# Moving three half-unit low-part subtractions of the weight stream from GpSimd into the VectorE per-edge peak loop

A Trainium2 kernel in raw Bass, reviewed for correctness before it was run.

## The reference

~~~python
import numpy as np
import jax
import jax.numpy as jnp
def _softmax(x, axis=-1):
    return jax.nn.softmax(x, axis=axis)
def _gelu(x):
    return jax.nn.gelu(x, approximate=True)
def _silu(x):
    return jax.nn.silu(x)
def _sigmoid(x):
    return jax.nn.sigmoid(x)
def _layernorm(x, axis=-1, eps=1e-05):
    m = jnp.mean(x, axis=axis, keepdims=True)
    v = jnp.var(x, axis=axis, keepdims=True)
    return (x - m) / jnp.sqrt(v + eps)
def _scatter_add(tgt, idx, src, axis=0):
    return tgt.at[idx].add(src)
def _segment_sum(src, seg, n):
    return jax.ops.segment_sum(src, seg, n)
kernel_name = 'mk_gnn_ffn_d1_gnn_r64_720781'
def setup_inputs(seed: int=0):
    np.random.seed(seed)
    _w = jnp.asarray
    def _rec_inputs():
        import jax
        import jax.numpy as jnp
        _gk = jax.random.key(seed)
        x = -0.0003929 + 0.9999 * jax.random.normal(jax.random.fold_in(_gk, 1), (256, 1024), jnp.float32)
        src = jax.random.randint(jax.random.fold_in(_gk, 2), (8192,), 0, 256, jnp.int32)
        dst = jnp.minimum((256 * jax.random.uniform(jax.random.fold_in(_gk, 3), (8192,)) ** 2.0).astype(jnp.int32), 16383)
        _o = jnp.argsort(dst, stable=True)
        src = src[_o]
        dst = dst[_o]
        return (x, src, dst)
    x, src, dst = _rec_inputs()
    def _L0_gnn_setup():
        import jax, jax.numpy as jnp
        import numpy as np
        NH, NO = (64, 192)
        N = NH + NO
        E_HH, E_OO, E_HO = (128, 640, 256)
        E = E_HH + E_OO + E_HO
        D = 1024
        key = jax.random.key(seed)
        ks = jax.random.split(key, 12)
        w = lambda k, s: jax.random.normal(k, s, jnp.float32) * 0.02
        return {'n_f': jax.random.normal(ks[0], (N, D), jnp.float32), 'W_hh': w(ks[1], (2 * D, D)), 'b_hh': jnp.zeros((D,), jnp.float32), 'W_oo': w(ks[2], (2 * D, D)), 'b_oo': jnp.zeros((D,), jnp.float32), 'W_ho': w(ks[3], (2 * D, D)), 'b_ho': jnp.zeros((D,), jnp.float32), 'W_a': w(ks[4], (D, 1)), 'b_a': jnp.zeros((1,), jnp.float32), 'W_hn': w(ks[5], (2 * D, D)), 'b_hn': jnp.zeros((D,), jnp.float32), 'W_on': w(ks[6], (2 * D, D)), 'b_on': jnp.zeros((D,), jnp.float32), 'edge_src': jax.random.randint(ks[7], (E,), 0, N, jnp.int32), 'edge_dst': jax.random.randint(ks[8], (E,), 0, N, jnp.int32)}
    _L0_gnn_all = _L0_gnn_setup()
    _L0_gnn_in = {k: v for k, v in _L0_gnn_all.items() if k in ('W_hh', 'b_hh', 'W_oo', 'b_oo', 'W_ho', 'b_ho', 'W_a', 'b_a', 'W_hn', 'b_hn', 'W_on', 'b_on')}
    del _L0_gnn_all
    def _L0_ffn_setup():
        import jax, jax.numpy as jnp
        import numpy as np
        TOP_K = 4
        key = jax.random.key(seed)
        ks = jax.random.split(key, 5)
        B, T, D = (2, 1024, 1024)
        P, PD = (256, 32)
        return {'x': jax.random.normal(ks[0], (B, T, D), dtype=jnp.float32), 'hasher_w': jax.random.normal(ks[1], (PD, D), dtype=jnp.float32) * 0.03, 'keys': jax.random.normal(ks[2], (P, PD), dtype=jnp.float32) * 0.1, 'values_down': jax.random.normal(ks[3], (P, D, PD), dtype=jnp.float32) * 0.01, 'values_up': jax.random.normal(ks[4], (P, PD, D), dtype=jnp.float32) * 0.01, 'scale': jnp.full((1,), 0.1, dtype=jnp.float32)}
    _L0_ffn_all = _L0_ffn_setup()
    _L0_ffn_in = {k: v for k, v in _L0_ffn_all.items() if k in ('hasher_w', 'keys', 'values_down', 'values_up', 'scale')}
    del _L0_ffn_all
    return {'x': x, 'src': src, 'dst': dst, 'L0_gnn_W_hh': _L0_gnn_in['W_hh'], 'L0_gnn_b_hh': _L0_gnn_in['b_hh'], 'L0_gnn_W_oo': _L0_gnn_in['W_oo'], 'L0_gnn_b_oo': _L0_gnn_in['b_oo'], 'L0_gnn_W_ho': _L0_gnn_in['W_ho'], 'L0_gnn_b_ho': _L0_gnn_in['b_ho'], 'L0_gnn_W_a': _L0_gnn_in['W_a'], 'L0_gnn_b_a': _L0_gnn_in['b_a'], 'L0_gnn_W_hn': _L0_gnn_in['W_hn'], 'L0_gnn_b_hn': _L0_gnn_in['b_hn'], 'L0_gnn_W_on': _L0_gnn_in['W_on'], 'L0_gnn_b_on': _L0_gnn_in['b_on'], 'L0_ffn_hasher_w': _L0_ffn_in['hasher_w'], 'L0_ffn_keys': _L0_ffn_in['keys'], 'L0_ffn_values_down': _L0_ffn_in['values_down'], 'L0_ffn_values_up': _L0_ffn_in['values_up'], 'L0_ffn_scale': _L0_ffn_in['scale']}
def reference(x, src, dst, L0_gnn_W_hh, L0_gnn_b_hh, L0_gnn_W_oo, L0_gnn_b_oo, L0_gnn_W_ho, L0_gnn_b_ho, L0_gnn_W_a, L0_gnn_b_a, L0_gnn_W_hn, L0_gnn_b_hn, L0_gnn_W_on, L0_gnn_b_on, L0_ffn_hasher_w, L0_ffn_keys, L0_ffn_values_down, L0_ffn_values_up, L0_ffn_scale):
    import jax
    import jax.numpy as jnp
    def _L0_gnn_ref(n_f, W_hh, b_hh, W_oo, b_oo, W_ho, b_ho, W_a, b_a, W_hn, b_hn, W_on, b_on, edge_src, edge_dst):
        import jax, jax.numpy as jnp
        import numpy as np
        NH, NO = (64, 192)
        N = NH + NO
        E_HH, E_OO, E_HO = (128, 640, 256)
        E = E_HH + E_OO + E_HO
        D = 1024
        feat = jnp.concatenate([n_f[edge_src], n_f[edge_dst]], axis=1)
        e_hh = jax.nn.relu(feat[:E_HH] @ W_hh + b_hh)
        e_oo = jax.nn.relu(feat[E_HH:E_HH + E_OO] @ W_oo + b_oo)
        e_ho = jax.nn.relu(feat[E_HH + E_OO:] @ W_ho + b_ho)
        e_f = jnp.concatenate([e_hh, e_oo, e_ho], axis=0)
        logit = (e_f @ W_a + b_a)[:, 0]
        m = jax.lax.stop_gradient(jax.ops.segment_max(logit, edge_dst, num_segments=N))
        ex = jnp.exp(logit - m[edge_dst])
        den = jax.ops.segment_sum(ex, edge_dst, num_segments=N)
        alpha = ex / den[edge_dst]
        z_f = jax.ops.segment_sum(alpha[:, None] * n_f[edge_src], edge_dst, num_segments=N)
        nf2 = jnp.concatenate([n_f, z_f], axis=1)
        h_new = jax.nn.relu(nf2[:NH] @ W_hn + b_hn)
        o_new = jax.nn.relu(nf2[NH:] @ W_on + b_on)
        return jnp.concatenate([h_new, o_new], axis=0)
    def _L0_ffn_ref(x, hasher_w, keys, values_down, values_up, scale):
        import jax, jax.numpy as jnp
        import numpy as np
        TOP_K = 4
        h = jnp.einsum('btd,pd->btp', x, hasher_w)
        sim = jnp.einsum('btp,np->btn', h, keys)
        vals, idx = jax.lax.top_k(sim, TOP_K)
        w = jax.nn.softmax(vals, axis=-1)
        out = jnp.zeros_like(x)
        for k in range(TOP_K):
            ik = idx[..., k]
            vd = values_down[ik]
            vu = values_up[ik]
            proj = jax.nn.silu(jnp.einsum('btd,btdp->btp', x, vd))
            o = jnp.einsum('btp,btpd->btd', proj, vu)
            out = out + o * w[..., k:k + 1]
        return x + out * scale
    x = x + _L0_gnn_ref(_layernorm(x, axis=-1), L0_gnn_W_hh, L0_gnn_b_hh, L0_gnn_W_oo, L0_gnn_b_oo, L0_gnn_W_ho, L0_gnn_b_ho, L0_gnn_W_a, L0_gnn_b_a, L0_gnn_W_hn, L0_gnn_b_hn, L0_gnn_W_on, L0_gnn_b_on, src, dst)
    x = x + _L0_ffn_ref(_layernorm(x, axis=-1)[None], L0_ffn_hasher_w, L0_ffn_keys, L0_ffn_values_down, L0_ffn_values_up, L0_ffn_scale)[0]
    return x
_drawn_inputs = setup_inputs
def setup_inputs(seed=0):
    import zlib
    import numpy as np
    out = dict(_drawn_inputs(seed))
    spreads = {'L0_gnn_b_hh': (0.0, 2.0),
     'L0_gnn_b_oo': (0.0, 2.0),
     'L0_gnn_b_ho': (0.0, 2.0),
     'L0_gnn_b_hn': (0.0, 0.1),
     'L0_gnn_b_on': (0.0, 0.1)}
    factors = {'L0_gnn_W_hh': 64.0,
     'L0_gnn_W_oo': 40.526,
     'L0_ffn_hasher_w': 8.0,
     'L0_ffn_keys': 8.0,
     'L0_ffn_values_down': 8.0,
     'L0_ffn_values_up': 8.0}
    for name, (base, spread) in spreads.items():
        noise = np.random.default_rng([zlib.crc32(name.encode()), seed]).standard_normal(out[name].shape)
        drawn = base * np.exp(spread * noise) if base else spread * noise
        out[name] = jnp.asarray(drawn.astype(out[name].dtype))
    for name, factor in factors.items():
        out[name] = (out[name] * factor).astype(out[name].dtype)
    return out
~~~

## The kernel before

This version passed the check below.

Parts that the change does not touch are left out, as marked.

~~~python
from contextlib import ExitStack
import concourse.bass as bass
from concourse import mybir
from concourse.alu_op_type import AluOpType as ALU
F32 = mybir.dt.float32
F32R = mybir.dt.float32r
BF16 = mybir.dt.bfloat16
F16 = mybir.dt.float16
I32 = mybir.dt.int32
U32 = mybir.dt.uint32
ACT = mybir.ActivationFunctionType
RMAX = bass.bass_isa.ReduceOp.max
P = 128
N = 256
NT = N // P
D = 1024
C = D // P
HALF = 512
NH = 64
PADN = N + 2 * NH
PADZ = N + NH
E = 8192
ET = E // P
FIRST_TILE = [0, 1, 6, ET]
BATCH = 2 * P
NB = E // BATCH
STACK_BASE = (64, 0, 128, 192)
STACK_HI = (0, 64, 0, 64)
SPANS = ((1,), (0,), (2,), (3,), (1, 0), (0, 2), (2, 3))
GROUP = 4
EG = ET // GROUP
OB = 8
HEAD_START = 4
POOL_TILES = 40
ACT_TILES = ET - POOL_TILES
ACT_HEAD = 8
XP = 256
PD = 32
TOPK = 4
GX = 16
NG = XP // GX
UNIT = 4096
WUNITS = 20
SLOT_W = WUNITS // 2
LAST = SLOT_W + NG
EPS = 1e-5
NEVER = -3.0e38
BLOCKS = GX * PD // P
def gnn_ffn(nc, x, src, dst, W_hh, b_hh, W_oo, b_oo, W_ho, b_ho, W_a, b_a, W_hn, b_hn, W_on, b_on,
            hasher_w, keys, values_down, values_up, scale, out):
    ctx = ExitStack()
    with ctx:
        def sb(name, shape, dt=F32, where=ctx):
            return where.enter_context(nc.sbuf_tensor(name, shape, dt))
        def sem(name):
            return ctx.enter_context(nc.semaphore(name))
        raw = sb("raw", [P, 2, UNIT])
        whi = sb("whi", [P, 2, UNIT], F32R)
        wlo = sb("wlo", [P, 2, UNIT], F32R)
        xt = sb("xt", [P, NT, D])
        wa_b = xt[:, 1, :]
        nf = sb("nf", [P, NT, D])
        nT_hi = sb("nT_hi", [P, C, PADN], F32R)
        nT_lo = sb("nT_lo", [P, C, PADN], F32R)
        iota = sb("iota", [P, N])
        iota16 = sb("iota16", [P, N], F16)
        node = sb("node", [P, 2])
        stack_neg = sb("stack_neg", [P, 4])
        spare = sb("spare", [P, 1])
        row_no = sb("row_no", [P, 1])
        ident = sb("ident", [P, P])
        sel = sb("sel", [5, 5, P], F32R)
        sel_ones = sb("sel_ones", [5, 1])
        bias_hi = sb("bias_hi", [5, D], F32R)
        bias_lo = sb("bias_lo", [5, D], F32R)
        segmax = sb("segmax", [P, N])
        segall = sb("segall", [P, N])
        logit = sb("logit", [P, ET])
        peak = sb("peak", [P, ET])
        ex = sb("ex", [P, ET])
        ex_16 = sb("ex_16", [P, ET], F16)
        ex_hi = sb("ex_hi", [P, ET])
        ex_lo = sb("ex_lo", [P, ET])
        idx_neg = sb("idx_neg", [P, 2, ET])
        idx_col = sb("idx_col", [P, 2, ET])
        scale_b = sb("scale_b", [P, 1])
        ba_b = sb("ba_b", [P, 1])
        stats = sb("stats", [P, NT, 2, 6])
        mv = sb("mv", [P, NT, 2])
        ln = sb("ln", [P, 5, NT])
        with ExitStack() as early:
            idx_rows = sb("idx_rows", [ET, 2, P], I32, early)
            idx_rowf = sb("idx_rowf", [ET, 2, P], F32, early)
            group_ends = sb("group_ends", [EG, 11], F32, early)
            bias = sb("bias", [5, D], F32, early)
        spans = sb("spans", [1, EG], I32)
        with ExitStack() as edge:
            tab_hi = sb("tab_hi", [P, NT, D], F32R, edge)
            tab_lo = sb("tab_lo", [P, NT, D], F32R, edge)
            tab_dst = sb("tab_dst", [P, 4, D], F32R, edge)
            onehot = sb("onehot", [P, 2, 6, BATCH], F32R, edge)
            node_gap = sb("node_gap", [P, 4, BATCH], F16, edge)
            idx_b = sb("idx_b", [P, 2, 2, BATCH], I32, edge)
            junk = sb("junk", [P, D], BF16, edge)
            pen = sb("pen", [P, N], F32, edge)
        group_rows = junk[0:EG, :].bitcast(I32)
        feat_hi = tab_dst[:, 0:2, :].rearrange("p a (c e) -> p (a c) e", e=P)
        feat_lo = tab_dst[:, 2:4, :].rearrange("p a (c e) -> p (a c) e", e=P)
# ... lines 109 to 112 left out
        keysT = sb("keysT", [PD, XP])
        with ExitStack() as late:
            pT = sb("pT", [P, NT, N], F32, late)
            rden = sb("rden", [P, N], F32, late)
            with ExitStack() as pairs:
                junk2 = sb("junk2", [P, 4, N], BF16, pairs)
                distance = sb("distance", [P, 4, N], F16, pairs)
# ... lines 120 to 138 left out
        ps = ctx.enter_context(nc.psum_tensor("ps", [P, 8 * HALF], F32))
# ... lines 140 to 180 left out
        segall_ready = sem("segall_ready")
        peak_done = sem("peak_done")
        diff_ready = sem("diff_ready")
        ex_ready = sem("ex_ready")
# ... lines 185 to 241 left out
        def _(sp):
# ... lines 243 to 249 left out
                if u == 16:
                    sp.wait_ge(seg_done, ET)
                    sp.dma_start(xt[:, 1, :], x_v[:, 1, :]).then_inc(x_again, 16)
                    sp.dma_start(hash_w[:], hasher_w).then_inc(hash_loaded, 16)
                    sp.dma_start(keys_n[:], keys.rearrange("(t p) w -> p t w", p=P)).then_inc(hash_loaded, 16)
                dst_ap = raw[:, s, :].rearrange("p (c n) -> p c n", c=4)
                sp.dma_start(dst_ap, unit_source[u]).then_inc(loaded[s], 16)
            sp.wait_ge(lo_ready[0], 2 * SLOT_W)
            sp.dma_start(raw_down, down_v[:, 0:GX, :]).then_inc(loaded[0], 16)
            with sp.Fori(0, NG - 1) as g:
                sp.wait_ge(lo_ready[0], 2 * g + 2 * (SLOT_W + 1))
                sp.dma_start(raw_down, down_v[:, bass.ds((g + 1) * GX, GX), :]).then_inc(loaded[0], 16)
                sp.wait_ge(lo_ready[1], 2 * g + 2 * SLOT_W)
                sp.dma_start(raw_up[1], up_v[:, bass.ds(g * BLOCKS, BLOCKS), :]).then_inc(loaded[1], 16)
            sp.wait_ge(lo_ready[0], 2 * LAST)
            sp.dma_start(raw_up[0], up_v[:, (NG - 1) * BLOCKS:NG * BLOCKS, :]).then_inc(loaded[0], 16)
            out_v = out.rearrange("(t p) n -> p t n", p=P)
            for n in range(2 * NT):
                t, cols = n // 2, slice((n % 2) * HALF, (n % 2 + 1) * HALF)
                sp.wait_ge(out_ready, n + 1)
                sp.dma_start(out_v[:, t, cols], xt[:, t, cols]).then_inc(stored, 16)
            sp.wait_ge(stored, 16 * 2 * NT)
        @block.gpsimd
        def _(pool):
            def load_batch(b, s):
                pool.dma_start(idx_b[:, s, 0, :], src[bass.ds(b * BATCH, BATCH)].partition_broadcast(P))\
                    .then_inc(batch_loaded[s], 16)
                pool.dma_start(idx_b[:, s, 1, :], dst[bass.ds(b * BATCH, BATCH)].partition_broadcast(P))\
                    .then_inc(batch_loaded[s], 16)
            load_batch(0, 0)
            load_batch(1, 1)
            made = [0]
            def constant(ins):
                made[0] += 1
                ins.then_inc(consts, 1)
                pool.wait_ge(consts, made[0])
            nc.gpsimd.memset(ident[:], 0.0).then_inc(pool_chain, 1)
            nc.gpsimd.memset(sel_ones[:], 1.0).then_inc(pool_chain, 1)
            pool.wait_ge(pool_chain, 2)
            constant(nc.gpsimd.affine_select(out=ident[:], in_=ident[:], compare_op=ALU.not_equal, fill=1.0,
                                             base=0, pattern=[[-1, P]], channel_multiplier=1))
            for col, part, base in ((0, 0, NH), (0, NH, 0), (1, 0, P), (1, NH, P + NH)):
                constant(nc.gpsimd.iota(node[part:part + NH, col:col + 1], pattern=[[0, 1]], base=base,
                                        channel_multiplier=1, allow_small_or_imprecise_dtypes=True))
            constant(nc.gpsimd.iota(row_no[:], pattern=[[0, 1]], base=0, channel_multiplier=1,
                                    allow_small_or_imprecise_dtypes=True))
            constant(nc.gpsimd.affine_select(out=sel[:], in_=sel_ones[:].unsqueeze(2).to_broadcast([5, 5, P]),
                                             compare_op=ALU.is_equal, fill=0.0, base=0, pattern=[[-1, 5], [0, P]],
                                             channel_multiplier=1))
            for T in (nT_hi, nT_lo):
                for at in (0, 3 * NH):
                    constant(nc.gpsimd.memset(T[:, :, at:at + NH].bitcast(F32), 0.0))
            constant(nc.gpsimd.iota(iota[:], pattern=[[1, N]], base=0, channel_multiplier=0,
                                    allow_small_or_imprecise_dtypes=True))
            constant(nc.gpsimd.tensor_copy(iota16[:], iota[:]))
            constant(nc.gpsimd.memset(segmax[:], NEVER))
            for q, base in enumerate(STACK_BASE):
                for part in (0, NH):
                    constant(nc.gpsimd.iota(stack_neg[part:part + NH, q:q + 1], pattern=[[0, 1]], base=-base,
                                            channel_multiplier=-1, allow_small_or_imprecise_dtypes=True))
            with pool.Fori(1, NB // 2) as i:
                for s in range(2):
                    pool.wait_ge(onehot_ready, 2 * i - 1 + s)
                    pool.wait_ge(onehot_dst, 2 * i - 1 + s)
                    load_batch(2 * i + s, s)
            def pool_lo(s, n, parts=(0, 1), down=False):
                for j in parts:
                    pool.wait_ge(hi_ready[s], 2 * n + j + 1)
                    nc.gpsimd.tensor_tensor(half(wlo, s, j, down), half(raw, s, j, down),
                                            half(whi, s, j, down).bitcast(F32), ALU.subtract)\
                        .then_inc(lo_ready[s], 1)
            pool_lo(1, 6)
            pool.wait_ge(seg_done, ET)
            nc.gpsimd.partition_all_reduce(segall[:], segmax[:], P, RMAX).then_inc(segall_ready, 1)
            for i in range(POOL_TILES):
                if i == HEAD_START:
                    pool_lo(0, 7)
                    pool_lo(1, 7, parts=(0,))
                nc.gpsimd.tensor_scalar(oh_src[:, ACT_TILES + i, :], iota16[:],
                                        idx_col[:, 0, ACT_TILES + i:ACT_TILES + i + 1], None,
                                        ALU.is_equal).then_inc(src_pool, 1)
            pool_lo(1, 7, parts=(1,))
            nc.gpsimd.memset(ones[:], 1.0).then_inc(pool_chain, 1)
            pool.wait_ge(paired, ET)
            nc.gpsimd.memset(zT_hi[:, :, NH:2 * NH].bitcast(F32), 0.0).then_inc(z_zeroed, 1)
            nc.gpsimd.memset(zT_lo[:, :, NH:2 * NH].bitcast(F32), 0.0).then_inc(z_zeroed, 1)
            pool_lo(0, SLOT_W, down=True)
            pool_lo(0, SLOT_W + 1, parts=(0,), down=True)
        @block.scalar
        def _(act):
            act.dma_start(group_rows, dst.rearrange("(g n) -> g n", g=EG)).then_inc(group_loaded, 16)
            act.dma_start(idx_rows[:, 0, :], src.rearrange("(t p) -> t p", p=P)).then_inc(idx_loaded, 16)
            act.dma_start(idx_rows[:, 1, :], dst.rearrange("(t p) -> t p", p=P)).then_inc(idx_loaded, 16)
            def root(k, first, last):
                act.wait_ge(var_ready, k)
                nc.scalar.activation(ln[:, 1, first:last], ln[:, 0, first:last], ACT.Sqrt).then_inc(root_ready, 1)
            def turn_hi(k):
                for t in range(NT):
                    act.wait_ge(turned, NT * k + t + 1)
                    for to, at, w in token_columns(k, t):
                        last = nc.scalar.activation(nT_hi[:, :, to:to + w], turned_cn[k][t][:, :, at:at + w], ACT.Copy)
                    last.then_inc(turned_hi, 1)
            def hi(s, n, first=False, down=False, other=False, parts=(0, 1)):
                act.wait_ge(loaded[s], 16 * n + 16)
                for j in parts:
                    if not first:
                        act.wait_ge(used[s], 2 * n + (0 if other else j - 1))
                    nc.scalar.activation(half(whi, s, j, down), half(raw, s, j, down), ACT.Copy)\
                        .then_inc(hi_ready[s], 1)
            root(1, 0, NT)
            for q, b in enumerate((b_hh, b_oo, b_ho, b_hn, b_on)):
                act.dma_start(bias[q:q + 1, :], b.rearrange("(a n) -> a n", a=1)).then_inc(small_loaded, 16)
            act.dma_start(scale_b[:], scale.partition_broadcast(P)).then_inc(small_loaded, 16)
            act.dma_start(ba_b[:], b_a.partition_broadcast(P)).then_inc(edge_loaded, 16)
            act.wait_ge(norm_ready, NT)
            act.dma_start(wa_b, W_a.rearrange("n a -> (n a)").partition_broadcast(P)).then_inc(edge_loaded, 16)
            hi(0, 0, first=True)
            act.wait_ge(small_loaded, 16 * 6)
            nc.scalar.activation(bias_hi[:], bias[:], ACT.Copy).then_inc(bias_ready, 1)
            for h in range(2):
                act.wait_ge(feat_done, h + 1)
                nc.scalar.activation(feat_hi[:, C * h:C * h + C, :].rearrange("p c e -> p (c e)"),
                                     bank(4 + 2 * h, 2), ACT.Copy).then_inc(feathi_ready, 1)
            hi(1, 0, first=True)
            turn_hi(0)
            hi(0, 1)
            hi(1, 1)
            hi(0, 2)
            def stack_onehot(b, s):
                for q in range(4):
                    nc.scalar.activation(node_gap[:, q, :], idx_b[:, s, 1, :], ACT.Abs,
                                         bias=stack_neg[:, q:q + 1]).then_inc(gap_ready, 1)
                for q in range(4):
                    act.wait_ge(gap_ready, 4 * b + (q + 1))
                    last = nc.scalar.activation(onehot[:, s, 2 + q, :], node_gap[:, q, :], ACT.Relu,
                                                bias=1.0, scale=-1.0)
                last.then_inc(onehot_dst, 1)
            act.wait_ge(consts, 22)
            for b in range(2):
                act.wait_ge(batch_loaded[b], 32)
                if b:
                    act.wait_ge(onehot_dst, b)
                stack_onehot(b, b)
            def table_hi(k, h):
                for t in range(NT):
                    if t == 0:
                        act.wait_ge(table_done, 2 * (k - 1) + h + 1)
                    else:
                        act.wait_ge(used[1], 4 * k + 2 * h + 2)
                    act.wait_ge(gathered, FIRST_TILE[k])
                    if h == 0:
                        nc.scalar.activation(tab_hi[:, t, :], bank(2 * t, 2), ACT.Copy).then_inc(tabhi_ready, 1)
                    else:
# ... lines 403 to 418 left out
            def next_onehots(it):
                for s in range(2):
# ... lines 421 to 423 left out
                    stack_onehot(2 * it + (s + 6), s)
            with act.Fori(0, 3) as it:
                next_onehots(it)
            hi(1, 6, parts=(0,))
            with act.Fori(3, 6) as it:
                next_onehots(it)
            hi(1, 6, parts=(1,))
            with act.Fori(6, ET // 4 - 3) as it:
                next_onehots(it)
            def measure(a, i, s):
# ... lines 434 to 445 left out
            act.wait_ge(seg_done, ET)
            with act.Fori(0, ACT_HEAD // 4) as m:
                source_rows(m)
            hi(0, 7)
            hi(1, 7)
            with act.Fori(ACT_HEAD // 4, ACT_TILES // 4 - 1) as m:
                source_rows(m)
            act.wait_ge(diff_ready, 1)
# ... lines 454 to 472 left out
            destination_rows(1, 1)
            with act.Fori(1, ET // OB // 2) as m:
                for b in range(2):
                    destination_rows(2 * m + b, b)
            hi(0, 8, parts=(0,))
            act.wait_ge(paired, ET)
            nc.scalar.activation(pT[:], bank(4, 2).rearrange("p (t n) -> p t n", t=NT)[:, :, 0:N], ACT.Copy)\
                .then_inc(pT_ready, 1)
            hi(0, 8, parts=(1,))
            act.wait_ge(z_ready, 1)
            nc.scalar.activation(zT_hi[:, :, 0:NH], high_cn[:, :, 0:NH], ACT.Copy)
# ... lines 484 to 501 left out
            def gT_hi_part(g, to=gT_hi):
                act.wait_ge(gT_done, g + 1)
                nc.scalar.activation(to[:].rearrange("p b n -> p (b n)"), t_cols, ACT.Copy)\
                    .then_inc(gThi_ready, 1)
            hi(0, SLOT_W + 1, down=True, parts=(0,))
            silu(0)
            hi(0, SLOT_W + 1, down=True, parts=(1,))
            hi(1, SLOT_W)
            with act.Fori(1, NG - 1) as g:
                gT_hi_part(g - 1)
                silu(g)
# ... lines 513 to 519 left out
        def _(dve):
            links = [0]
            def link(ins):
                links[0] += 1
                ins.then_inc(chain, 1)
                dve.wait_ge(chain, links[0])
            def lo(s, n, down=False, parts=(0, 1)):
                for j in parts:
                    dve.wait_ge(hi_ready[s], 2 * n + (j + 1))
                    nc.vector.tensor_tensor(half(wlo, s, j, down), half(raw, s, j, down),
# ... lines 530 to 586 left out
            nc.vector.tensor_copy(idx_rowf[:], idx_rows[:]).then_inc(idx_float, 1)
            lo(0, 0)
            dve.wait_ge(bias_ready, 1)
            nc.vector.tensor_tensor(bias_lo[:], bias[:], bias_hi[:].bitcast(F32), ALU.subtract).then_inc(bias_ready, 1)
            for h in range(2):
                dve.wait_ge(feathi_ready, h + 1)
                both = slice(C * h, C * h + C)
                nc.vector.tensor_tensor(feat_lo[:, both, :].rearrange("p c e -> p (c e)"), bank(4 + 2 * h, 2),
                                        feat_hi[:, both, :].rearrange("p c e -> p (c e)").bitcast(F32),
                                        ALU.subtract).then_inc(featlo_ready, 1)
            lo(1, 0)
            turn_lo(0)
            dve.wait_ge(smallT, 1)
# ... lines 600 to 602 left out
            nc.vector.tensor_copy(spans[:], bank(5)[0:1, 0:EG]).then_inc(small_ready, 1)
            lo(0, 1)
            lo(1, 1)
            lo(0, 2)
            def table_lo(k, h):
                for t in range(NT):
                    if h == 0:
                        dve.wait_ge(tabhi_ready, 6 * (k - 1) + t + 1)
                        nc.vector.tensor_tensor(tab_lo[:, t, :], bank(2 * t, 2), tab_hi[:, t, :].bitcast(F32),
                                                ALU.subtract).then_inc(tablo_ready, 1)
                    else:
                        for q in (2 * t, 2 * t + 1):
                            at = STACK_HI[q]
                            dve.wait_ge(tabhi_ready, 6 * (k - 1) + NT + q + 1)
                            nc.vector.tensor_tensor(tab_dst[NH - at:P - at, q, :], bank(4 + 2 * t, 2)[at:at + NH, :],
                                                    tab_dst[at:at + NH, q, :].bitcast(F32),
                                                    ALU.subtract).then_inc(tablo_ready, 1)
            def make_onehot(b, s, free=True):
                dve.wait_ge(batch_loaded[s], 32 * (b // 2 + 1))
                if free:
                    dve.wait_ge(gathered, 2 * b - 2)
                for j in range(NT):
                    last = nc.vector.tensor_scalar(onehot[:, s, j, :], idx_b[:, s, 0, :], node[:, j:j + 1], None,
                                                   ALU.is_equal)
                last.then_inc(onehot_ready, 1)
            def edge_tile(i, q):
                dve.wait_ge(gathered, i + 1)
                nc.vector.scalar_tensor_tensor(out=junk[:], in0=bank(2 * q, 2), scalar=0.0, in1=wa_b[:],
                                               op0=ALU.max, op1=ALU.mult,
                                               accum_out=logit[:, bass.ds(i, 1)]).then_inc(dot_done, 1)
                if not isinstance(i, int) or i:
                    dve.wait_ge(seg_done, i)
                nc.vector.tensor_scalar(pen[:], iota[:], idx_col[:, 1, bass.ds(i, 1)], NEVER,
                                        ALU.not_equal, ALU.mult).then_inc(pen_ready, 1)
                dve.wait_ge(pen_ready, i + 1)
                dve.wait_ge(dot_done, i + 1)
                nc.vector.scalar_tensor_tensor(out=segmax[:], in0=pen[:], scalar=logit[:, bass.ds(i, 1)],
                                               in1=segmax[:], op0=ALU.add, op1=ALU.max).then_inc(seg_done, 1)
            dve.wait_ge(consts, 14)
            make_onehot(0, 0, free=False)
            dve.wait_ge(feat_done, 2)
            make_onehot(1, 1, free=False)
            dve.wait_ge(small_ready, 1)
            dve.wait_ge(edge_loaded, 32)
            edge_tile(0, pair_of(0))
            for k in (1, 2):
                lo(1, 2 * k)
                lo(0, 2 * k + 1)
                table_lo(k, 0)
                lo(1, 2 * k + 1)
                lo(0, 2 * k + 2)
                table_lo(k, 1)
                for i in range(FIRST_TILE[k], min(FIRST_TILE[k + 1], 8)):
                    edge_tile(i, pair_of(i))
                    if i % 2 == 1:
                        make_onehot(i // 2 + 2, (i // 2) % 2)
            def loop_onehot(it, s):
                dve.wait_ge(batch_loaded[s], 32 * it + 128)
                dve.wait_ge(gathered, 4 * it + 2 * s + 10)
                for j in range(NT):
                    last = nc.vector.tensor_scalar(onehot[:, s, j, :], idx_b[:, s, 0, :], node[:, j:j + 1], None,
                                                   ALU.is_equal)
                last.then_inc(onehot_ready, 1)
            LOOPS = ET // 4 - 2
            with dve.Fori(0, LOOPS - 1) as it:
                for j in range(4):
                    edge_tile(4 * it + 8 + j, pair_of(8 + j))
                    if j % 2 == 1:
                        loop_onehot(it, j // 2)
            for i in range(ET - 4, ET):
                edge_tile(i, pair_of(i))
            dve.wait_ge(seg_done, ET)
            link(nc.vector.tensor_scalar(logit[:], logit[:], ba_b[:, 0:1], None, ALU.add))
            dve.wait_ge(segall_ready, 1)
            def edge_peak(i, s):
                nc.vector.scalar_tensor_tensor(out=junk2[:, s, :], in0=iota[:], scalar=idx_col[:, 1, bass.ds(i, 1)],
                                               in1=segall[:], op0=ALU.is_equal, op1=ALU.mult,
                                               accum_out=peak[:, bass.ds(i, 1)]).then_inc(peak_done, 1)
            for s in range(4):
                edge_peak(s, s)
            with dve.Fori(1, ET // 4) as i:
                for s in range(4):
                    dve.wait_ge(peak_done, 4 * i - 3 + s)
                    edge_peak(4 * i + s, s)
            dve.wait_ge(peak_done, ET)
            link(nc.vector.tensor_scalar(peak[:], peak[:], ba_b[:, 0:1], None, ALU.add))
            nc.vector.tensor_tensor(peak[:], logit[:], peak[:], ALU.subtract).then_inc(diff_ready, 1)
            dve.wait_ge(ex_ready, 2)
            link(nc.vector.tensor_copy(ex_hi[:], ex_16[:]))
            nc.vector.tensor_tensor(ex_lo[:], ex[:], ex_hi[:], ALU.subtract).then_inc(ex_split, 1)
            dve.wait_ge(ex_split, 1)
            def onehot_rows(i, s):
                for part, e in enumerate((ex_hi, ex_lo)):
                    last = nc.vector.tensor_scalar(oh_dst[:, s, part, :], iota16[:], idx_col[:, 1, bass.ds(i, 1)],
                                                   e[:, bass.ds(i, 1)], ALU.is_equal, ALU.mult)
                last.then_inc(oh_ready, 1)
            for s in range(OB - 1):
                onehot_rows(s, s)
            with dve.Fori(1, ET // OB) as i:
                for s in range(OB - 1):
                    dve.wait_ge(paired, OB * i + (s - OB + 1))
                    onehot_rows(OB * i + s, s)
            dve.wait_ge(den_ready, 1)
            link(nc.vector.tensor_scalar(rden[:], bank(6)[:, 0:N], 1e-30, None, ALU.max))
            link(nc.vector.reciprocal(rden[:], rden[:]))
            for t in range(NT):
                last = nc.vector.tensor_tensor(pT[:, t, :], pT[:, t, :], rden[:], ALU.mult)
            last.then_inc(pTn_ready, 1)
            dve.wait_ge(hash_turned, 1)
            nc.vector.tensor_copy(hashT[:].rearrange("p c w -> p (c w)"), bank(7)[:, 0:C * PD])
            nc.vector.tensor_copy(keysT[:], bank(7)[0:PD, XP:2 * XP]).then_inc(hash_ready, 1)
            lo(0, 8)
            dve.wait_ge(zhi_ready, 1)
            nc.vector.tensor_tensor(zT_lo[:, :, 0:NH], high_cn[:, :, 0:NH], zT_hi[:, :, 0:NH].bitcast(F32),
                                    ALU.subtract)
            nc.vector.tensor_tensor(zT_lo[:, :, 2 * NH:PADZ], high_cn[:, :, NH:N],
                                    zT_hi[:, :, 2 * NH:PADZ].bitcast(F32), ALU.subtract).then_inc(zlo_ready, 1)
            lo(1, 8)
            lo(0, 9)
            lo(1, 9)
            dve.wait_ge(x_again, 16)
            for t in range(NT):
                if t == 0:
                    dve.wait_ge(nodes_done, 1)
                else:
                    dve.wait_ge(used[1], 2 * SLOT_W)
                nc.vector.scalar_tensor_tensor(out=xt[:, t, :], in0=bank(2 * t, 2), scalar=0.0,
                                               in1=xt[:, t, :], op0=ALU.max, op1=ALU.add).then_inc(x2_ready, 1)
                dve.wait_ge(x2_ready, t + 1)
                layer_norm(2 + t, (t,))
            turn_lo(1)
            dve.wait_ge(hT_done, 1)
            nc.vector.tensor_copy(hT_sb[:], bank(1)[0:PD, 0:N]).then_inc(hT_copied, 1)
            dve.wait_ge(sim_done, 1)
            link(nc.vector.tensor_copy(sim[:], bank(2).rearrange("p (t n) -> p t n", t=NT)))
            for t in range(NT):
                last = nc.vector.max(top[:, t, :], sim[:, t, :])
            link(last)
            for t in range(NT):
                nc.vector.tensor_scalar(tope[:, t, TOPK:2 * TOPK], top[:, t, 0:TOPK], top[:, t, 0:1], None,
                                        ALU.subtract)
                last = nc.vector.max_index(topi[:, t, :], top[:, t, :], sim[:, t, :])
            last.then_inc(top_ready, 1)
            dve.wait_ge(top_ready, 1)
            link(nc.vector.tensor_copy(topf[:], topi[:]))
            dve.wait_ge(tope_ready, NT)
            link(nc.vector.reciprocal(tsum[:, :, 1], tsum[:, :, 0]))
            for t in range(NT):
                link(nc.vector.tensor_scalar(tope[:, t, 0:TOPK], tope[:, t, 0:TOPK], tsum[:, t, 1:2], None, ALU.mult))
                link(nc.vector.tensor_scalar(route[:, t, :], iota[:], topf[:, t, 0:1], tope[:, t, 0:1],
                                             ALU.is_equal, ALU.mult))
                for k in range(1, TOPK):
                    link(nc.vector.tensor_scalar(rtmp[:, t, :], iota[:], topf[:, t, k:k + 1], tope[:, t, k:k + 1],
                                                 ALU.is_equal, ALU.mult))
                    link(nc.vector.tensor_tensor(route[:, t, :], route[:, t, :], rtmp[:, t, :], ALU.add))
            def weigh(g):
                dve.wait_ge(silu_ready, g + 1)
                for t in range(NT):
                    w = route[:, t, bass.ds(g * GX, GX)].unsqueeze(2).to_broadcast([P, GX, PD])
# ... lines 762 to 770 left out
            dve.wait_ge(lo_ready[0], 2 * (SLOT_W + 1) + 1)
            lo(0, SLOT_W + 1, down=True, parts=(1,))
            for t in range(NT):
                nc.vector.tensor_tensor(xt[:, t, :], xt[:, t, :], nf[:, t, :], ALU.add)
            lo(1, SLOT_W)
            with dve.Fori(1, NG - 1) as g:
                gT_lo_part(g - 1)
                weigh(g)
                lo(0, g + (SLOT_W + 1), down=True)
                lo(1, g + SLOT_W)
            gT_lo_part(NG - 2)
            weigh(NG - 1)
            lo(0, LAST)
            gT_lo_part(NG - 1, gT_last_lo, gT_last_hi)
            for n in range(2 * NT):
# ... lines 786 to 790 left out
        def _(pe):
# ... lines 792 to 827 left out
            w_lo = [wlo[:, s, :].rearrange("p (c n) -> p c n", c=4) for s in range(2)]
            def gather(q, s, odd, stacks=(0, 1, 2, 3), first=None):
                edges = slice(odd * P, (odd + 1) * P)
                for t in range(NT):
                    if first is not None:
                        pe.wait_ge(tablo_ready, 6 * (first - 1) + t + 1)
                    for h in range(2):
                        for part, tab in enumerate((tab_hi, tab_lo)):
# ... lines 836 to 838 left out
                for n in stacks:
                    if first is not None:
                        pe.wait_ge(tablo_ready, 6 * (first - 1) + NT + n + 1)
                    for h in range(2):
                        last = nc.tensor.matmul(bank(2 * q + h), onehot[:, s, 2 + n, edges],
# ... lines 844 to 901 left out
            for k in (1, 2):
# ... lines 903 to 907 left out
                for i in range(FIRST_TILE[k], min(FIRST_TILE[k + 1], 2 * GROUP)):
                    pe.wait_ge(onehot_ready, i // 2 + 1)
                    pe.wait_ge(onehot_dst, i // 2 + 1)
                    if i >= 4:
                        pe.wait_ge(dot_done, i - 1 if i == FIRST_TILE[2] - 1 else i - 3)
                    gather(pair_of(i), (i // 2) % 2, i % 2, first=k if i == FIRST_TILE[k] else None)
            def gather_group(it, stacks):
                for j in range(GROUP):
# ... lines 916 to 918 left out
                    gather(pair_of(2 * GROUP + j), j // 2, j % 2, stacks)
            with pe.Fori(0, EG - 2) as it:
                span = pe.value_load(spans[0:1, bass.ds(it + 2, 1)], min_val=0, max_val=9)
                for number, stacks in enumerate(SPANS):
                    with pe.If(span == number):
                        gather_group(it, stacks)
                with pe.If(span >= len(SPANS)):
                    gather_group(it, (0, 1, 2, 3))
            pe.wait_ge(dot_done, ET)
            sel_cols = sel[:].rearrange("q b n -> q (b n)")
            for t, first in enumerate((3 * P + NH, 4 * P)):
                for g in range(2):
                    add_bias(bank(2 * t + g), sel_cols[:, first:first + P], g)
            def new_nodes(aT_hi, aT_lo, columns, u, first_kind, stop=False, parts=(0, 1)):
                s = u % 2
                tiles = tuple(enumerate(columns[:1] if first_kind else columns[1:]))
# ... lines 935 to 942 left out
                if stop:
                    for t, at in tiles:
                        for j in parts:
                            if t == 0:
                                pe.wait_ge(lo_ready[s], 2 * (u // 2) + j + 1)
# ... lines 948 to 952 left out
                    return
                for j in parts:
                    pe.wait_ge(lo_ready[s], 2 * (u // 2) + j + 1)
                    for t, at in tiles:
# ... lines 957 to 962 left out
            new_nodes(nT_hi, nT_lo, own, 14, False)
            new_nodes(nT_hi, nT_lo, own, 15, False, parts=(0,))
            def pair(m, s, start=False, stop=False):
                if s == OB - 1:
# ... lines 967 to 977 left out
            for s in range(OB):
                pair(0, s, start=s == 0)
            with pe.Fori(1, ACT_TILES // OB) as m:
                pe.wait_ge(src_act, OB * m + OB)
                for s in range(OB):
                    pair(m, s)
            with pe.Fori(ACT_TILES // OB, ET // OB - 1) as m:
                pe.wait_ge(src_pool, OB * m + (OB - ACT_TILES))
                for s in range(OB):
# ... lines 987 to 1008 left out
            last.then_inc(z_ready, 1)
            new_nodes(nT_hi, nT_lo, own, 15, False, parts=(1,))
            pe.wait_ge(zlo_ready, 1)
            pe.wait_ge(z_zeroed, 2)
# ... lines 1013 to 1062 left out
            turn_group(0)
            with pe.Fori(1, NG - 1) as g:
                pe.wait_ge(silu_ready, g)
                down(g)
# ... lines 1067 to 1083 left out
_INS = ['x', 'src', 'dst', 'L0_gnn_W_hh', 'L0_gnn_b_hh', 'L0_gnn_W_oo', 'L0_gnn_b_oo', 'L0_gnn_W_ho', 'L0_gnn_b_ho',
        'L0_gnn_W_a', 'L0_gnn_b_a', 'L0_gnn_W_hn', 'L0_gnn_b_hn', 'L0_gnn_W_on', 'L0_gnn_b_on', 'L0_ffn_hasher_w',
        'L0_ffn_keys', 'L0_ffn_values_down', 'L0_ffn_values_up', 'L0_ffn_scale']
def kernel(**inputs):
    import numpy as _np
    import concourse.bacc as _bacc
    from concourse import mybir as _mybir
    from concourse.bass_utils import run_bass_kernel_spmd as _run
    nc = _bacc.Bacc("TRN2", target_bir_lowering=False, num_devices=1)
    arrays, args = {}, []
    for name in _INS:
        a = _np.ascontiguousarray(inputs[name])
        arrays[f"in_{name}_dram"] = a
        args.append(nc.dram_tensor(f"in_{name}_dram", a.shape, _mybir.dt.from_np(a.dtype), kind="ExternalInput").ap())
    out = nc.dram_tensor("out_0_dram", (N, D), _mybir.dt.float32, kind="ExternalOutput").ap()
# ... lines 1099 to 1102 left out
~~~

## The change

Three of the four halves of the low parts of weight units 14 and 15 were computed on GpSimd in between its source one-hot tiles, which delayed those tiles. The change gives three of the four halves to VectorE. The `edge_peak` loop is cut into two stretches: `lo(0, 7)` follows the first, and the first half of unit 15 follows the second. GpSimd keeps only the last half, after its 40 tiles, so both engines should finish this phase sooner.

~~~diff
--- before.py
+++ after.py
@@ -29,9 +29,8 @@
 SPANS = ((1,), (0,), (2,), (3,), (1, 0), (0, 2), (2, 3))
 GROUP = 4
 EG = ET // GROUP
 OB = 8
-HEAD_START = 4
 POOL_TILES = 40
 ACT_TILES = ET - POOL_TILES
 ACT_HEAD = 8
 XP = 256
@@ -321,11 +320,8 @@
             pool_lo(1, 6)
             pool.wait_ge(seg_done, ET)
             nc.gpsimd.partition_all_reduce(segall[:], segmax[:], P, RMAX).then_inc(segall_ready, 1)
             for i in range(POOL_TILES):
-                if i == HEAD_START:
-                    pool_lo(0, 7)
-                    pool_lo(1, 7, parts=(0,))
                 nc.gpsimd.tensor_scalar(oh_src[:, ACT_TILES + i, :], iota16[:],
                                         idx_col[:, 0, ACT_TILES + i:ACT_TILES + i + 1], None,
                                         ALU.is_equal).then_inc(src_pool, 1)
             pool_lo(1, 7, parts=(1,))
@@ -679,12 +675,14 @@
                                                in1=segall[:], op0=ALU.is_equal, op1=ALU.mult,
                                                accum_out=peak[:, bass.ds(i, 1)]).then_inc(peak_done, 1)
             for s in range(4):
                 edge_peak(s, s)
-            with dve.Fori(1, ET // 4) as i:
-                for s in range(4):
-                    dve.wait_ge(peak_done, 4 * i - 3 + s)
-                    edge_peak(4 * i + s, s)
+            for first, last, unit, parts in ((1, ET // 8, 0, (0, 1)), (ET // 8, ET // 4, 1, (0,))):
+                with dve.Fori(first, last) as i:
+                    for s in range(4):
+                        dve.wait_ge(peak_done, 4 * i - 3 + s)
+                        edge_peak(4 * i + s, s)
+                lo(unit, 7, parts=parts)
             dve.wait_ge(peak_done, ET)
             link(nc.vector.tensor_scalar(peak[:], peak[:], ba_b[:, 0:1], None, ALU.add))
             nc.vector.tensor_tensor(peak[:], logit[:], peak[:], ALU.subtract).then_inc(diff_ready, 1)
             dve.wait_ge(ex_ready, 2)
~~~

## The check

The check is the build for the chip, then a run in the instruction-level simulator with its race detector on. The run must end, and the outputs must be finite and agree with the reference within bounds. The ways it can end:

A. it passes
B. a data race: two accesses to the same memory (SBUF, PSUM or DRAM) that nothing orders, a PSUM bank conflict among them
C. a semaphore race: a wait that different increments can meet, or an increment or clear that is not ordered with a wait and can change what the wait sees
D. deadlock or hang: instructions wait on each other for ever, whether the build finds the cycle, the simulator stops, or the run times out
E. NaN or inf turns up in an output or on the way
F. wrong values: finite, but they differ from the reference by more than the check allows
G. a read of memory that was never written or still holds another tile's data, or an access out of bounds
H. the build refuses the kernel: no space, an operand or instruction that the hardware rules do not allow, or a check of the builder such as low-precision accumulation
I. the chip stops the program with an error

## The review, before the run

**Split of the peak loop.** `ET` is 64, so the trips are 1..7 and 8..15. With the four peeled calls, all 64 `edge_peak` calls remain. At i=8, s=0 the wait is `peak_done` >= 29, and call number 29 is i=7, s=0, the previous user of `junk2` slot 0. `peak_done` still ends at 64. Reusing the Python name `last` is harmless, because later code assigns it before use. Safe.

**Buffers of unit 14 (slot 0, n=7).** `lo(0, 7)` waits for `hi_ready[0]` >= 15 and 16. ACT raises these in `hi(0, 7)`, after `loaded[0]` >= 128 and `used[0]` >= 13 and 14. PE has therefore finished with the old half of `wlo[0]` before VectorE overwrites it. The earlier increments of `lo_ready[0]`, for units 0 to 12, also come from VectorE, so this semaphore now has one incrementing engine through n=9. Safe.

**Hang.** `hi(0, 7)` and `hi(1, 7)` stand before ACT's `wait_ge(diff_ready, 1)`. They need only loads and PE's use of units 12 and 13. VectorE's new waits therefore do not depend on `diff_ready`, which VectorE raises later. PE waits longer for unit 15, but the visible code shows no cycle.

**`lo_ready[1]` at n=7.** Before the change, GpSimd raised both counts of this unit in program order: half 0 brought 14 to 15, and half 1 brought 15 to 16. Now VectorE computes half 0 through `lo(unit, 7, parts=parts)` with unit 1 and parts `(0,)`. GpSimd still runs `pool_lo(1, 7, parts=(1,))`. Both increment `lo_ready[1]` by one.

Something would have to order the two increments. GpSimd's half 1 waits only for `hi_ready[1]` >= 16. ACT raises that after `used[1]` >= 14, which concerns unit 13. VectorE's half 0 waits for `hi_ready[1]` >= 15. Up to these two halves, GpSimd waits for nothing that VectorE does after `seg_done`, and VectorE waits for nothing from GpSimd after `segall_ready`. The Trainium skill's "Trainium Architecture — The Big Picture" says engines run in parallel and synchronize only through semaphores, so these two increments are unordered.

PE calls `new_nodes(nT_hi, nT_lo, own, 15, False, parts=(0,))`, whose wait is `lo_ready[s]` >= `2 * (u // 2) + j + 1` = 15. Starting from 14, either increment meets it. If GpSimd's half 1 lands first, PE is released and reads half 0 of `wlo[1]`, which still holds unit 13's low part, while VectorE may yet write it.

The bad order is also plausible. VectorE has 64 fp32 passes of 256 elements, about 0.35 to 0.4 µs each, so over 20 µs, plus `lo(0, 7)` before the half in question. GpSimd has 40 one-input passes of 256 elements, roughly 0.3 to 0.4 µs each, so perhaps 12 to 16 µs after the all-reduce. It no longer has three subtractions in between.

The kernel orders a similar hand-over later: `dve.wait_ge(lo_ready[0], 2 * (SLOT_W + 1) + 1)` stands before VectorE adds its half after GpSimd's. No such wait was added here. This is the place that deserves the least trust.

**Other waits on `lo_ready[1]`.** PE's later wait for 16 needs both increments and is unambiguous. `pool_lo(1, 6)` precedes `segall_ready` in GpSimd's program, and VectorE waits for that semaphore, so unit 13's counts do not mix with these.

**Numerics and build.** The subtraction is the same fp32 operation on another engine. No allocation, shape or dtype changes. A stale low part would be finite and small, so a value comparison alone might miss it. The race detector should object at the ambiguous wait, or else at the unordered read and write of `wlo[1]`.

Chances: A 5%, B 19%, C 70%, D 2%, E 0.5%, F 2%, G 0.5%, H 0.5%, I 0.5%.

Forecast: C

## The result

The version failed with a semaphore race.

~~~text
SemaphoreRace: Pool (I-271) increments semaphore 112:lo_ready1 from 15 to 16 and is not ordered after PE (I-3428)'s wait for it >= 15, which can be met by DVE (I-1569) (incremented it to 15) and also by this update: on hardware the wait may pass after either.
~~~

## The repair

A later version passed the same check. Against the failing version:

~~~diff
--- before.py
+++ after.py
@@ -311,26 +311,24 @@
                     pool.wait_ge(onehot_ready, 2 * i - 1 + s)
                     pool.wait_ge(onehot_dst, 2 * i - 1 + s)
                     load_batch(2 * i + s, s)
             def pool_lo(s, n, parts=(0, 1), down=False):
                 for j in parts:
                     pool.wait_ge(hi_ready[s], 2 * n + j + 1)
                     nc.gpsimd.tensor_tensor(half(wlo, s, j, down), half(raw, s, j, down),
                                             half(whi, s, j, down).bitcast(F32), ALU.subtract)\
                         .then_inc(lo_ready[s], 1)
-            pool_lo(1, 6)
             pool.wait_ge(seg_done, ET)
             nc.gpsimd.partition_all_reduce(segall[:], segmax[:], P, RMAX).then_inc(segall_ready, 1)
             for i in range(POOL_TILES):
                 nc.gpsimd.tensor_scalar(oh_src[:, ACT_TILES + i, :], iota16[:],
                                         idx_col[:, 0, ACT_TILES + i:ACT_TILES + i + 1], None,
                                         ALU.is_equal).then_inc(src_pool, 1)
-            pool_lo(1, 7, parts=(1,))
             nc.gpsimd.memset(ones[:], 1.0).then_inc(pool_chain, 1)
             pool.wait_ge(paired, ET)
             nc.gpsimd.memset(zT_hi[:, :, NH:2 * NH].bitcast(F32), 0.0).then_inc(z_zeroed, 1)
             nc.gpsimd.memset(zT_lo[:, :, NH:2 * NH].bitcast(F32), 0.0).then_inc(z_zeroed, 1)
             pool_lo(0, SLOT_W, down=True)
             pool_lo(0, SLOT_W + 1, parts=(0,), down=True)
         @block.scalar
         def _(act):
             act.dma_start(group_rows, dst.rearrange("(g n) -> g n", g=EG)).then_inc(group_loaded, 16)
@@ -654,40 +652,42 @@
                         make_onehot(i // 2 + 2, (i // 2) % 2)
             def loop_onehot(it, s):
                 dve.wait_ge(batch_loaded[s], 32 * it + 128)
                 dve.wait_ge(gathered, 4 * it + 2 * s + 10)
                 for j in range(NT):
                     last = nc.vector.tensor_scalar(onehot[:, s, j, :], idx_b[:, s, 0, :], node[:, j:j + 1], None,
                                                    ALU.is_equal)
                 last.then_inc(onehot_ready, 1)
             LOOPS = ET // 4 - 2
-            with dve.Fori(0, LOOPS - 1) as it:
-                for j in range(4):
-                    edge_tile(4 * it + 8 + j, pair_of(8 + j))
-                    if j % 2 == 1:
-                        loop_onehot(it, j // 2)
+            for first, last, parts in ((0, 5, (0,)), (5, 9, (1,)), (9, LOOPS - 1, ())):
+                with dve.Fori(first, last) as it:
+                    for j in range(4):
+                        edge_tile(4 * it + 8 + j, pair_of(8 + j))
+                        if j % 2 == 1:
+                            loop_onehot(it, j // 2)
+                lo(1, 6, parts=parts)
             for i in range(ET - 4, ET):
                 edge_tile(i, pair_of(i))
             dve.wait_ge(seg_done, ET)
             link(nc.vector.tensor_scalar(logit[:], logit[:], ba_b[:, 0:1], None, ALU.add))
             dve.wait_ge(segall_ready, 1)
             def edge_peak(i, s):
                 nc.vector.scalar_tensor_tensor(out=junk2[:, s, :], in0=iota[:], scalar=idx_col[:, 1, bass.ds(i, 1)],
                                                in1=segall[:], op0=ALU.is_equal, op1=ALU.mult,
                                                accum_out=peak[:, bass.ds(i, 1)]).then_inc(peak_done, 1)
             for s in range(4):
                 edge_peak(s, s)
-            for first, last, unit, parts in ((1, ET // 8, 0, (0, 1)), (ET // 8, ET // 4, 1, (0,))):
+            for first, last, unit in ((1, ET // 8, 0), (ET // 8, ET // 4, 1)):
                 with dve.Fori(first, last) as i:
                     for s in range(4):
                         dve.wait_ge(peak_done, 4 * i - 3 + s)
                         edge_peak(4 * i + s, s)
-                lo(unit, 7, parts=parts)
+                lo(unit, 7)
             dve.wait_ge(peak_done, ET)
             link(nc.vector.tensor_scalar(peak[:], peak[:], ba_b[:, 0:1], None, ALU.add))
             nc.vector.tensor_tensor(peak[:], logit[:], peak[:], ALU.subtract).then_inc(diff_ready, 1)
             dve.wait_ge(ex_ready, 2)
             link(nc.vector.tensor_copy(ex_hi[:], ex_16[:]))
             nc.vector.tensor_tensor(ex_lo[:], ex[:], ex_hi[:], ALU.subtract).then_inc(ex_split, 1)
             dve.wait_ge(ex_split, 1)
             def onehot_rows(i, s):
                 for part, e in enumerate((ex_hi, ex_lo)):
~~~

## Which parts matter

Each of these was run through the same check:

- the repair without its part at lines 679 to 679 (from `for first, last, unit, parts in ((1, ET // 8, 0, (0, 1)), (ET // 8, ET`) of the failing version: passed the check
- only the part of the repair at lines 320 to 320 (from `pool_lo(1, 6)`) of the failing version: deadlocked ("DeadlockException: Deadlock detected! / simulate(): machine quiescent with 59 timeline(s) still parked — deadlock: /   core 0 I-1565: parked on SemWait { wait: SyncWait { sync_type: semaphore, id: 110, ant_name: Some("hi_ready1"), wait_mode: sem_ge_imm, wait_value: Some(15), wait_reg: None }, receive_overhead_ns: 7 }")
- only the part of the repair at lines 327 to 327 (from `pool_lo(1, 7, parts=(1,))`) of the failing version: deadlocked ("DeadlockException: Deadlock detected! / simulate(): machine quiescent with 49 timeline(s) still parked — deadlock: /   core 0 I-1749: parked on SemWait { wait: SyncWait { sync_type: semaphore, id: 110, ant_name: Some("hi_ready1"), wait_mode: sem_ge_imm, wait_value: Some(17), wait_reg: None }, receive_overhead_ns: 7 }")
- only the part of the repair at lines 663 to 667 (from `with dve.Fori(0, LOOPS - 1) as it:`) of the failing version: failed with a data race ("RaceCondition: Single-core race (core 0) / READ(raw) without proper synchronization with prior op WRITE(raw) that updates loaded1 to 128, but this READ only waited on loaded1 >= 112. The prior op is SDMA packets on HWDGE queue of SP (qSPDynamicHW) engines 0,1,2,3,4,5,6,7,8,9,10,11,12,13,14,15 (#17 on engine 0). / Prior Instruction I-83 :  SP DMACopy wait:S[lo_ready1]>=14 out=[dt.float32@raw_set+4096:[[8192, 128], [1, 4096]]] in=[dt.float32@in_L0_gnn_W_on_dram_set+4096:[[8192, 128], [1, 4096]]] queue=qSPDynamicHW mode=Copy oob_is_err=True cce_op=AluOpType")
- only the part of the repair at lines 684 to 684 (from `lo(unit, 7, parts=parts)`) of the failing version: failed with a data race ("RaceCondition: Single-core race (core 0) / WRITE(wlo) without proper synchronization with prior op WRITE(wlo) which is DVE instruction #399, but this WRITE is only synchronized with DVE instructions through #330. / Prior Instruction I-1571 : DVE TensorTensor wait:S[hi_ready1]>=16 out=[dt.float32r@wlo_set+6144:[[8192, 128], [1, 2048]]] in=[dt.float32@raw_set+6144:[[8192, 128], [1, 2048]], dt.float32@whi_set+6144:[[8192, 128], [1, 2048]]] op=AluOpType.subtract  update:S[lo_ready1]++1")
- the repair without its part at lines 320 to 320 (from `pool_lo(1, 6)`) of the failing version: failed with a data race ("RaceCondition: Single-core race (core 0) / READ(raw) without proper synchronization with prior op WRITE(raw) that updates loaded1 to 128, but this READ only waited on loaded1 >= 112. The prior op is SDMA packets on HWDGE queue of SP (qSPDynamicHW) engines 0,1,2,3,4,5,6,7,8,9,10,11,12,13,14,15 (#17 on engine 0). / Prior Instruction I-83 :  SP DMACopy wait:S[lo_ready1]>=14 out=[dt.float32@raw_set+4096:[[8192, 128], [1, 4096]]] in=[dt.float32@in_L0_gnn_W_on_dram_set+4096:[[8192, 128], [1, 4096]]] queue=qSPDynamicHW mode=Copy oob_is_err=True cce_op=AluOpType")

## Why

**The fault.** Two engines each raise `lo_ready[1]` once for unit 15, and nothing orders the two increments. VectorE computes half 0 through `lo(unit, 7, parts=parts)`, with unit 1 and parts `(0,)`. GpSimd still computes half 1 through `pool_lo(1, 7, parts=(1,))`. Before the change GpSimd did both halves, so program order fixed which came first.

**The arithmetic.** Units 1 to 11 in slot 1 give six calls of `lo(1, n)`, so VectorE brings `lo_ready[1]` to 12. `pool_lo(1, 6)` brings it to 14. PE's call `new_nodes(nT_hi, nT_lo, own, 15, False, parts=(0,))` waits for `2 * (u // 2) + j + 1` = 15, which matches the wait in the message. From 14, either engine's increment reaches 15.

In the checked run VectorE made 14 to 15 and GpSimd made 15 to 16. After `seg_done`, GpSimd's half waits only for `hi_ready[1]` >= 16, which ACT raises. It follows neither VectorE's half nor PE's wait. If it came first, PE would be released for a half of `wlo[1]` that VectorE had not finished writing.

**What removes it.** Two lines answer the message: the removal of `pool_lo(1, 7, parts=(1,))` and the change to `lo(unit, 7)`. VectorE then raises 15 for half 0 and 16 for half 1 in its own order, so 15 can only mean that half 0 is done. This is a cure, because the count again names the half.

The runs show that the two lines belong together.
- With only the GpSimd line removed, nobody computes half 1 and `lo_ready[1]` stops at 15. PE's later call for unit 15, `parts=(1,)`, needs 16. The parked wait for `hi_ready1` >= 17 fits VectorE's `lo(1, 8)`, which comes later (2·8 + 0 + 1). The load that would feed it presumably waits for 16; that line is left out.
- With only `lo(unit, 7)` changed, both engines write half 1. The tool reports two unordered writes of `wlo`, at offset 6144, which is slot 1, second half.

**What has nothing to do with it.** The new `for` header without `parts` is tidying: the repair without it passed.

The removal of `pool_lo(1, 6)` and the split of the `edge_tile` loop move unit 13 to VectorE. They are a second pair.
- With only the removal, unit 13's low part is never made and the count stays at 12. SP's load of unit 15 waits for `lo_ready1` >= 14. VectorE's later `lo(unit, 7, parts=parts)` waits for `hi_ready1` >= 15, which ACT raises only after that load.
- With only the split, or with the repair lacking the removal, unit 13 is computed twice. Four increments then start from 12, VectorE's two before GpSimd's, so 14 no longer means that all the reads of `raw` are done: GpSimd's are still to come. Unit 15's load (`loaded1` to 128) overwrites `raw` under a reader that waited for only 112.

By reading, the fault does not need this second pair. `pool_lo(1, 6)` precedes `segall_ready` on GpSimd, and VectorE waits for that before `lo(unit, 7, ...)`.

**The smallest part of this repair** that answers the message, by reading, is the two unit-15 lines alone, not run. The evidence does not settle whether that version passes.

## On a chip

Yes, it could do harm: if GpSimd's increment landed first, PE could multiply with half 0 of `wlo[1]` still holding unit 13's low part, or partly overwritten, giving finite but wrong sums with no error. This rests on the code, on the tool's words that "on hardware the wait may pass after either", and on the Trainium skill's "Trainium Architecture — The Big Picture", which says that engines synchronize only through semaphores; in the checked run VectorE came first, and no chip run is shown.

## The review in hindsight

The review forecast the right letter and the right place. The deciding step was to list who increments `lo_ready[1]` for unit 15, find no order between the two, and set PE's wait beside them: "Starting from 14, either increment meets it." It also pointed to the later hand-over on `lo_ready[0]`, where VectorE does wait before adding its half.

Its time estimate pointed the other way from the run. It put VectorE at over 20 µs and GpSimd at perhaps 12 to 16 µs, which suggests that GpSimd would come first. The tool's message shows VectorE bringing the count to 15 and GpSimd to 16. The estimate left out when ACT raises `hi_ready[1]` to 16, on which GpSimd's half depends; the evidence does not show whether that made the difference. The forecast did not need it, since the missing order alone is the fault.

## What to carry to other kernels

When part of a job moves to another engine, list every increment of the semaphore that counts it and ask whether each threshold still stands for one fixed set of them. A wait for less than the total of two engines' increments may be met by either engine's unless something orders them; where nothing does, add a wait that orders them or keep all the parts of one unit on one engine, then check each threshold again. Move each part as a pair, out of one engine and into the other: in the runs above, removing alone deadlocked and adding alone gave a data race.
